# A change to a kernel

A Trainium2 kernel in raw Bass. Each change is traced through the code before it is run; then its result is given, and at the end why.

## The inputs

From the reference program:

~~~python
kernel_name = 'mk_conv_seq_d4_conv_nchw256_r4_f172ab'
~~~

The reference program's inputs, by name, type and shape:

~~~text
x: float32 [8, 64, 16, 16]
L0_conv_Wq: float32 [8, 64]
L0_conv_bq: float32 [8]
L0_conv_Wk: float32 [8, 64]
L0_conv_bk: float32 [8]
L0_conv_Wv: float32 [32, 64]
L0_conv_bv: float32 [32]
L0_conv_Wo: float32 [64, 32]
L0_conv_bo: float32 [64]
L0_conv_gamma: float32 [1]
L1_conv_Wq: float32 [8, 64]
L1_conv_bq: float32 [8]
L1_conv_Wk: float32 [8, 64]
L1_conv_bk: float32 [8]
L1_conv_Wv: float32 [64, 64]
L1_conv_bv: float32 [64]
L2_conv_gamma0: float32 [64]
L2_conv_beta0: float32 [64]
L2_conv_w0: float32 [64, 64, 3, 3]
L2_conv_gamma1: float32 [64]
L2_conv_beta1: float32 [64]
L2_conv_w1: float32 [64, 64, 3, 3]
L3_conv_weight: float32 [4, 4, 16]
L3_conv_bias: float32 [4, 16]
~~~

## The kernel

This version passes the check below. Parts that the changes do not touch are left out, as marked.

~~~python
from contextlib import ExitStack
import concourse.bass as bass
import numpy as np
from concourse import mybir
F32 = mybir.dt.float32
F16 = mybir.dt.float16
BF16 = mybir.dt.bfloat16
U32 = mybir.dt.uint32
ALU = mybir.AluOpType
ACT = mybir.ActivationFunctionType
AX = mybir.AxisListType
P = 128
B, C, H, W = 8, 64, 16, 16
G = 2
PAIRS = B // G
N = H * W
CH = N // P
FREE = PAIRS * N
LAYERS = 2
ITERS = LAYERS * PAIRS
CQ = C // 8
CV = C // 2
PARTS = ((0, 0), (0, 1), (1, 0), (1, 1), (0, 2), (2, 0), (1, 2), (2, 1))
SPLIT = 3
BLOCK = 32
PART_ROWS = (0, 64, 96)
TAPS = 9
WP = W + 2
HALF = 512
Q = 4
CJ = C // Q
NTOT = B * N
BN_EPS = 1e-5
M2 = 2
WARM = (4, 13, 2, 14, 3, 15)
WARM_START = (6, 1, 2)
WARM_ATTENTION = (1, 1, 4, 2)
E_SQUARE_MIN = 1e-37
FP16_ROOM = 128.0
(P_BQK0, P_BQK1, P_GAMMA, P_BO, P_BV0, P_BV1, P_BNG0, P_BNB0, P_BNG1, P_BNB1,
 P_BIAS3) = range(11)
P_W3 = 11
P_COLS = P_W3 + Q * Q
K_ID = 0
K_MH = K_ID + P
K_FIRST = K_MH + 1
K_AVG = K_FIRST
K_DIF = K_AVG + P
K_REP = K_DIF + P
K_ONES = K_REP + P
K_MASKJ = K_ONES + P
K_HOT = K_MASKJ + C
K_EXPO = K_HOT + Q
K_EPSN = K_EXPO + Q
K_OWN = K_EPSN + C
K_COLS = K_OWN + G * P
A_P0, A_V0, A_O0, A_P1, A_V1 = (P * n for n in range(5))
A_COLS = 5 * P
def constants():
    part = np.arange(P)
    same_c = part[:, None] % C == part[None, :] % C
    same_g = part[:, None] // C == part[None, :] // C
    k = np.zeros((P, K_COLS), np.float32)
    k[:, K_ID:K_ID + P] = np.eye(P)
    k[:, K_AVG:K_AVG + P] = 0.5 * same_c
    k[:, K_DIF:K_DIF + P] = np.where(same_c, np.where(same_g, 0.5, -0.5), 0)
    k[:, K_REP:K_REP + P] = (part[:, None] % CJ == part[None, :] % CJ) / NTOT
    k[:, K_ONES:K_ONES + P] = 1.0 / (P * C * TAPS)
    k[:, K_MASKJ:K_MASKJ + C] = part[:, None] % CJ == part[None, :C] % CJ
    k[:, K_HOT:K_HOT + Q] = (part[:, None] % C) // CJ == np.arange(Q)
    k[:, K_EXPO] = -0.5
    k[:, K_EXPO + 1:K_EXPO + Q] = -0.5 * k[:, K_HOT + 1:K_HOT + Q]
    k[:C, K_EPSN:K_EPSN + C] = BN_EPS * NTOT * np.eye(C)
    k[:, K_MH] = -0.5
    for g in range(G):
        k[:, K_OWN + g * P:K_OWN + (g + 1) * P] = same_c * (part[:, None] // C == g)
    return k
def selectors():
    out = np.zeros((P, 3, P), np.float16)
    out[:, 0] = np.eye(P)
    for g in range(G):
        for n, pair in enumerate(PARTS):
            for o in range(2):
                for ch in range(CQ):
                    row = PART_ROWS[pair[o]] + (o * G + g) * CQ + ch
                    out[row, 1 + o, g * C + n * CQ + ch] = 1.0
    return out
def build(nc, x, attn_w, params, consts, select, conv_w, out):
    with ExitStack() as ctx:
        def sb(name, shape, dt=F32):
            return ctx.enter_context(nc.sbuf_tensor(name, shape, dt))
        def sem(name):
            return ctx.enter_context(nc.semaphore(name))
# ... lines 94 to 96 left out
        kst = sb("kst", [P, K_COLS])
        half = sb("half", [P, 3, P], F16)
# ... lines 99 to 103 left out
        qk = sb("qk", [P, ITERS, 2, N], BF16)
        vt = sb("vt", [P, 2, CH, P])
        negmax = sb("negmax", [P, 2, G * CH])
        total = sb("total", [P, 2, G * CH])
        lntot = sb("lntot", [P, 2, G * CH])
        shift = sb("shift", [P, 2, CH, P])
        shift_t = sb("shift_t", [P, 2, N], BF16)
        ones16 = sb("ones16", [P, P], BF16)
        probs = sb("probs", [P, 2, G, CH, N])
        stats = [sb(f"stats{n}", [P, 6 * k]) for n, k in ((0, PAIRS), (1, PAIRS), (2, 1))]
        mv = [sb(f"mv{n}", [P, 2]) for n in range(3)]
        npre = sb("npre", [P, 1])
        nxm = sb("nxm", [P, 1])
        nscale = sb("nscale", [P, 1])
        rstd = [sb(f"rstd{n}", [P, 1]) for n in range(2)]
        bn_s = [sb(f"bn_s{n}", [P, 1]) for n in range(2)]
        bn_b = [sb(f"bn_b{n}", [P, 1]) for n in range(2)]
        bn_t = [sb(f"bn_t{n}", [P, 8]) for n in range(2)]
        sign = [sb(f"sign{n}", [P, TAPS, C]) for n in range(2)]
        taps = [sb(f"taps{n}", [P, TAPS, C], BF16) for n in range(2)]
        wabs = [sb(f"wabs{n}", [P, 1]) for n in range(2)]
        esq, einv, eps1 = (sb(name, [P, 1]) for name in ("esq", "einv", "eps1"))
        emean = sb("emean", [P, 2])
        z0 = [sb(f"z0{n}", [P, N]) for n in range(2)]
        act32 = sb("act32", [P, FREE])
        base = sb("base", [P, N])
        conv_in = [[sb(f"conv_in{n}{g}", [P, PAIRS, H + 2, WP], F16) for g in range(G)] for n in range(2)]
# ... lines 131 to 135 left out
        cov_q = sb("cov_q", [P, Q, Q])
# ... lines 137 to 154 left out
        banks = [ctx.enter_context(nc.psum_tensor(f"bank{n}", [P, HALF], F32)) for n in range(8)]
# ... lines 156 to 158 left out
        pb_conv = [[banks[n] for n in ns] for ns in ((0, 1, 4, 5), (6, 7, 2, 0))]
        pb_small = banks[3]
        pb_e = banks[5]
        pb_yt = banks[4:6]
        pb_gram = banks[1]
        pb_out = pb_conv[1]
        pb_warm = banks[6]
        pb_q = banks[0]
        pb_mean = banks[7]
        R_COL = 8
        pb_bias = banks[4]
        pb_means = banks[2]
        x_in = [sem(f"x_in{n}") for n in range(PAIRS)]
        p0_in, vo0_in, aw1_in = sem("p0_in"), sem("vo0_in"), sem("aw1_in")
        prm_in, id_in, half_in, kst_in = sem("prm_in"), sem("id_in"), sem("half_in"), sem("kst_in")
        cw_in = [sem(f"cw_in{n}") for n in range(2)]
        pads_set = sem("pads_set")
        wv0_mm, wv0_set, const0_set = sem("wv0_mm"), sem("wv0_set"), sem("const0_set")
        gbo_set = sem("gbo_set")
# ... lines 178 to 184 left out
        rows_mm, rows_out = sem("rows_mm"), sem("rows_out")
        shift_set, ones16_set = sem("shift_set"), sem("ones16_set")
        pow2_out = sem("pow2_out")
        t_mm, exp_out = sem("t_mm"), sem("exp_out")
        pv_mm, x_out = sem("pv_mm"), sem("x_out")
        dve_step, w3_set = sem("dve_step"), sem("w3_set")
        sign_out, taps_out = sem("sign_out"), sem("taps_out")
        wabs_out, e_mm = sem("wabs_out"), sem("e_mm")
        bn_v, pivot_set = sem("bn_v"), sem("pivot_set")
        comb_mm = sem("comb_mm")
        stats0_raw, stats0_out, eps1_set = sem("stats0_raw"), sem("stats0_out"), sem("eps1_set")
        var_out, rstd_out = sem("var_out"), sem("rstd_out")
        scale_out, shift0_set = sem("scale_out"), sem("shift0_set")
        shift_part, eps_set = sem("shift_part"), sem("eps_set")
        act_out, hi0_out, hi1_out = sem("act_out"), sem("hi0_out"), sem("hi1_out")
        hi1_dve = sem("hi1_dve")
        lo0_out, lo1_out, lo1_first = sem("lo0_out"), sem("lo1_out"), sem("lo1_first")
        conv_mm, stats_out, z0_out = sem("conv_mm"), sem("stats_out"), sem("z0_out")
        base_out, last_stats, x_last = sem("base_out"), sem("last_stats"), sem("x_last")
        yc_out, pre_out, xc_out = sem("yc_out"), sem("pre_out"), sem("xc_out")
        yt_mm, yt_out = sem("yt_mm"), sem("yt_out")
        gram_mm, cov_out, cov_mm = sem("gram_mm"), sem("cov_out"), sem("cov_mm")
        sum_mm, zc_out = sem("sum_mm"), sem("zc_out")
        sum_out, means_mm = sem("sum_out"), sem("means_mm")
        pivot_out, root_out, root2_out, piv_out = sem("pivot_out"), sem("root_out"), sem("root2_out"), sem("piv_out")
# ... lines 210 to 215 left out
        def x_of(i):
            lay, b = divmod(i, PAIRS)
            return xs[lay][:, b * N:(b + 1) * N]
        def wait_x(eng, i):
            if i < PAIRS:
                eng.wait_ge(x_in[i], 16)
            else:
                eng.wait_ge(x_out, i - PAIRS + 1)
        def mixed(i):
            return pb_pv[:, 0:N] if i < ITERS - 1 else pb_v[:, 0:N]
        def lanes(g):
            return slice(g * C, (g + 1) * C)
        def quarter(q):
            return slice(q * N, (q + 1) * N)
        def proj(i):
            return (banks[7] if i in (1, 3) else pb_pv)[:, N:2 * N]
        def bias_of(i):
            return P_BQK0 if i < PAIRS else P_BQK1
        def tops(t):
            return t.bitcast(BF16)[:, 1::2]
        def shifts_of(i, part):
            return shift[:, i % 2].rearrange("p u (g c) -> p g u c", g=G)[:, :, :, part]
        def shift_tops(i, part):
            view = shift[:, i % 2].bitcast(BF16)
            return view.rearrange("p u (g c) -> p g u c", g=G)[:, :, :, 2 * part + 1]
        def padded(t, rows, q):
            return t[rows, q, 1:H + 1, 1:W + 1]
        def img(ap):
            return ap.rearrange("p (r w) -> p r w", r=H)
        @block.sync
        def _(sp):
            sp.dma_start(xs[0][:, quarter(0)], x[:, quarter(0)]).then_inc(x_in[0], 16)
            sp.dma_start(prm[:], params).then_inc(prm_in, 16)
            sp.dma_start(xs[0][:, quarter(1)], x[:, quarter(1)]).then_inc(x_in[1], 16)
            sp.dma_start(half[:], select).then_inc(half_in, 16)
            for b in range(2, PAIRS):
                sp.dma_start(xs[0][:, quarter(b)], x[:, quarter(b)]).then_inc(x_in[b], 16)
            sp.dma_start(aw[:, A_P1:], attn_w[:, A_P1:]).then_inc(aw1_in, 16)
            sp.dma_start(kst[:, 0:K_FIRST], consts[:, 0:K_FIRST]).then_inc(id_in, 16)
            for n in range(2):
                sp.dma_start(cw[n][:], conv_w[n].rearrange("p (t c) -> p t c", t=TAPS)).then_inc(cw_in[n], 16)
            sp.dma_start(kst[:, K_FIRST:], consts[:, K_FIRST:]).then_inc(kst_in, 16)
            for k in range(2):
                sp.wait_ge(res_act, k + 1)
# ... lines 260 to 264 left out
        def _(pool):
# ... lines 266 to 269 left out
            def later_parts(i):
                pool.wait_ge(part0_out, i + 1)
                pool.wait_ge(part2_out, i)
                some = cut[PART_ROWS[1]:P, i]
                nc.gpsimd.tensor_tensor(some, some, tops(some), ALU.subtract).then_inc(part1_out, 1)
                pool.wait_ge(part1_out, i + 1)
                some = cut[PART_ROWS[2]:P, i]
                nc.gpsimd.tensor_tensor(some, some, tops(some), ALU.subtract).then_inc(part2_out, 1)
            def shifts(i):
                pool.wait_ge(ln_out, i + 1)
                pool.wait_ge(part2_out, 2 if i == 0 else min(max(i + 2, PAIRS), ITERS))
                if i == 0:
                    pool.wait_ge(shift_set, 1)
# ... lines 283 to 299 left out
            for i in range(ITERS - 1):
# ... lines 301 to 304 left out
                if 1 <= i < len(zeroed):
                    pool.wait_ge(part2_out, min(max(i + 4, PAIRS), ITERS))
                    nc.gpsimd.memset(zeroed[i], 0).then_inc(pads_set, 1)
                    pool.wait_ge(pads_set, i + 1)
            pool.wait_ge(prm_in, 16)
            pool.wait_ge(x_out, PAIRS)
            nc.gpsimd.tensor_scalar(base[:], x_of(ITERS - 1), prm[:, P_BV1:P_BV1 + 1], 1.0,
                                    ALU.add, ALU.mult).then_inc(base_out, 1)
            pool.wait_ge(base_out, 1)
            pool.wait_ge(id_in, 16)
            mh = kst[:, K_MH:K_MH + 1]
            for n in range(2):
                pool.wait_ge(sign_out, n + 1)
                pool.wait_ge(pow2_out, n + 1)
                nc.gpsimd.tensor_scalar(taps[n][:], sign[n][:], bn_t[n][:, 2:3], 1.0,
                                        ALU.mult, ALU.mult).then_inc(taps_out, 1)
            for n in range(2):
                pool.wait_ge(var_out, n + 1)
                if n == 1:
                    pool.wait_ge(lo1_out, PAIRS - 1)
                nc.gpsimd.tensor_tensor(rstd[n][:], mv[n][:, 1:2], mh, ALU.pow).then_inc(rstd_out, 1)
                pool.wait_ge(rstd_out, n + 1)
                pool.wait_ge(z0_out, n + 1)
                nc.gpsimd.tensor_tensor(bn_s[n][:], bn_t[n][:, 4:5], rstd[n][:], ALU.mult).then_inc(scale_out, 1)
                pool.wait_ge(scale_out, n + 1)
                nc.gpsimd.tensor_tensor(bn_b[n][:], mv[n][:, 0:1], bn_s[n][:], ALU.mult).then_inc(shift_part, 1)
                pool.wait_ge(shift_part, n + 1)
                nc.gpsimd.tensor_tensor(bn_b[n][:], bn_t[n][:, 5:6], bn_b[n][:], ALU.subtract).then_inc(shift0_set, 1)
                pool.wait_ge(shift0_set, n + 1)
                for q in range(1, PAIRS):
                    pool.wait_ge(act_out, n * (PAIRS - 1) + q)
                    if q == 1:
                        pool.wait_ge(hi1_dve, n + 1)
                    else:
                        pool.wait_ge(hi1_out, n * (PAIRS - 1) + q)
                    nc.gpsimd.tensor_tensor(padded(conv_in[n][1], lanes(0), q), img(act32[lanes(1), quarter(q)]),
                                            padded(conv_in[n][1], lanes(1), q), ALU.subtract).then_inc(lo1_out, 1)
            pool.wait_ge(lo1_out, 2 * (PAIRS - 1))
            expo = [kst[:, K_EXPO + q:K_EXPO + q + 1] for q in range(Q)]
            pivot = tt[:].rearrange("p i r -> p (i r)")[:, ::2 * Q + 1]
            pool.wait_ge(pivot_out, 1)
            nc.gpsimd.tensor_tensor(root[:], pivot[:, 0:2], kst[:, K_EXPO:K_EXPO + 2], ALU.pow).then_inc(root_out, 1)
            pool.wait_ge(root_out, 1)
            pool.wait_ge(pivot_out, 2)
# ... lines 349 to 353 left out
        def _(act):
# ... lines 355 to 358 left out
            def value_weights():
                nc.scalar.activation(gbo[:], prm[:, P_BO:P_BO + 1], ACT.Identity,
                                     scale=prm[:, P_GAMMA:P_GAMMA + 1]).then_inc(gbo_set, 1)
                act.wait_ge(wv0_mm, 1)
                nc.scalar.activation(wv0[:], pb_e[:, 0:P], ACT.Identity,
                                     scale=prm[:, P_GAMMA:P_GAMMA + 1]).then_inc(wv0_set, 1)
                act.wait_ge(gbo_set, 1)
                nc.scalar.activation(const0[:], pb_e[:, P:P + 1], ACT.Identity, scale=prm[:, P_GAMMA:P_GAMMA + 1],
                                     bias=gbo[:]).then_inc(const0_set, 1)
            def totals(i, g):
                if i >= 2:
                    act.wait_ge(shift_out, i - 1)
                act.wait_ge(max_out, 2 * i + g + 1)
                for t in range(CH):
                    n = g * CH + t
                    part = pb_s[(2 * i + g) % 3][:, t * N:(t + 1) * N]
                    nc.scalar.activation(part, part, ACT.Exp,
                                         bias=negmax[:, i % 2, n:n + 1],
                                         accum_out=total[:, i % 2, n:n + 1]).then_inc(total_out, 1)
                if g == 1:
                    act.wait_ge(total_out, 4 * i + 4)
                    nc.scalar.activation(lntot[:, i % 2, :], total[:, i % 2, :], ACT.Ln).then_inc(ln_out, 1)
            def exps(i):
                if i >= 2:
                    act.wait_ge(pv_mm, i - 1)
                for g in range(G):
                    act.wait_ge(t_mm, 2 * i + g + 1)
                    nc.scalar.activation(probs[:, i % 2, g], pb_t[g][:].rearrange("p (t n) -> p t n", t=CH),
                                         ACT.Exp).then_inc(exp_out, 1)
            def shift_rows(i):
                act.wait_ge(rows_mm, i + 1)
                if i >= 2:
                    act.wait_ge(t_mm, 2 * (i - 1))
                nc.scalar.activation(shift_t[:, i % 2, :], pb_rows, ACT.Identity).then_inc(rows_out, 1)
            value_weights()
            totals(0, 0)
# ... lines 395 to 405 left out
                if i + 1 < ITERS:
                    shift_rows(i + 1)
            for n in range(2):
                act.wait_ge(cw_in[n], 16)
                nc.scalar.activation(sign[n][:], cw[n][:], ACT.Sign).then_inc(sign_out, 1)
            act.wait_ge(last_stats, 1)
            nc.scalar.activation(xs[LAYERS][:, quarter(PAIRS - 1)], mixed(ITERS - 1), ACT.Identity).then_inc(x_last, 1)
            act.wait_ge(x_last, 1)
            for n in range(2):
                act.wait_ge(rstd_out, n + 1)
                act.wait_ge(z0_out, n + 1)
                act.wait_ge(pads_set, 4)
                beta = bn_t[n][:, 5:6]
                for g, hi_out in enumerate((hi0_out, hi1_out)):
                    rows = lanes(g)
                    nc.scalar.activation(padded(conv_in[n][g], rows, 0), img(z0[n][rows]), ACT.Relu,
                                         scale=rstd[n][rows], bias=beta[rows]).then_inc(hi_out, 1)
                act.wait_ge(shift0_set, n + 1)
                for q in range(1, PAIRS):
                    src = xs[LAYERS][:, quarter(q)] if n == 0 else pb_conv[0][q][:, 0:N]
                    if n == 1:
                        act.wait_ge(lo0_out, q + 1)
                        act.wait_ge(lo1_out, q)
                    nc.scalar.activation(act32[:, quarter(q)], src, ACT.Relu, scale=bn_s[n][:],
                                         bias=bn_b[n][:]).then_inc(act_out, 1)
                    if q >= 2:
                        rows = lanes(1)
                        nc.scalar.activation(padded(conv_in[n][1], rows, q), img(src[rows]), ACT.Relu,
                                             scale=bn_s[n][rows], bias=bn_b[n][rows]).then_inc(hi1_out, 1)
            act.wait_ge(comb_mm, 3)
            act.wait_ge(pivot_set, 2)
            nc.scalar.activation(npre[:], pb_small[:, 0:1], ACT.Identity, scale=nscale[:],
                                 bias=nxm[:]).then_inc(pre_out, 1)
            act.wait_ge(pre_out, 1)
            for q in range(PAIRS):
                nc.scalar.activation(xc[:, quarter(q)], xs[LAYERS][:, quarter(q)], ACT.Identity,
                                     bias=npre[:]).then_inc(xc_out, 1)
            for q in range(PAIRS):
                act.wait_ge(yt_mm, q + 1)
                nc.scalar.activation(yt[:, 2 * q:2 * q + 2],
                                     pb_yt[q % 2][:, 0:2 * P].rearrange("p (k g c) -> p k g c", k=2, g=G),
                                     ACT.Identity).then_inc(yt_out, 1)
            act.wait_ge(sum_mm, 1)
            nc.scalar.activation(dmean[:], pb_bias[:, 0:1], ACT.Identity, scale=-2.0 / NTOT).then_inc(dmean_out, 1)
            act.wait_ge(dmean_out, 1)
            for q in range(2):
                nc.scalar.activation(zc[:, quarter(q)], yc[:, quarter(q)], ACT.Identity,
                                     bias=dmean[:]).then_inc(zc_out, 1)
            act.wait_ge(root_out, 1)
            for n in range(2):
                if n:
                    act.wait_ge(hot_out, 1)
                nc.scalar.activation(hot01[n][:], hot01[0][:] if n else hot, ACT.Identity,
                                     scale=root[:, n:n + 1]).then_inc(hot_out, 1)
            for q in range(2, PAIRS):
                nc.scalar.activation(zc[:, quarter(q)], yc[:, quarter(q)], ACT.Identity,
                                     bias=dmean[:]).then_inc(zc_out, 1)
            for k in range(0, PAIRS, 2):
                act.wait_ge(fin_mm, k + 1)
                nc.scalar.activation(res[:, k], pb_out[k][:, 0:N], ACT.Identity,
                                     bias=prm[:, P_BIAS3:P_BIAS3 + 1]).then_inc(res_act, 1)
        @block.tensor
        def _(pe):
            mm = nc.tensor.matmul
            ident = kst[:, K_ID:K_ID + P]
            def value_weights():
                pe.wait_ge(vo0_in, 16)
                pe.wait_ge(prm_in, 16)
                mm(pb_e[:, 0:P], aw[0:C, A_V0:A_V0 + P], aw[0:C, A_O0:A_O0 + P], start=True, stop=True)
                mm(pb_e[:, P:P + 1], aw[0:C, A_O0:A_O0 + P], prm[0:C, P_BV0:P_BV0 + 1],
                   start=True, stop=True).then_inc(wv0_mm, 1)
            one = nc.const_aps.tensor(1.0, (P, 1), BF16)
            filler, filled = one.to_broadcast([P, P]), one.to_broadcast([P, HALF])
            def keep_warm(count, bank=pb_warm):
                for _ in range(count):
                    mm(bank[:], filler, filled, start=True, stop=True)
            def project(i):
                wait_x(pe, i)
                if i in (0, PAIRS):
                    pe.wait_ge(p0_in if i == 0 else aw1_in, 16)
                if i >= 2:
                    pe.wait_ge(part0_out, i - 1 if i < PAIRS else i)
                w = A_P0 if i < PAIRS else A_P1
                mm(proj(i), aw[:, w:w + P], x_of(i), start=True, stop=True).then_inc(proj_mm, 1)
            def replicate(i):
                pe.wait_ge(part2_out, i + 1)
                if i == 0:
                    pe.wait_ge(half_in, 16)
                else:
                    pe.wait_ge(qk_out, i)
                for o in range(2):
                    last = mm(pb_rep[:, o * N:(o + 1) * N], half[:, 1 + o, :], tops(cut[:, i]), start=True, stop=True)
                last.then_inc(rep_mm, 1)
            def values(i):
                if i >= PAIRS:
# ... lines 501 to 507 left out
                for t in range(CH):
                    last = mm(pb_v[:, t * P:(t + 1) * P], x_of(i)[:, t * P:(t + 1) * P], wv,
                              start=True, stop=True)
                last.then_inc(v_mm, 1)
            def scores(i):
                pe.wait_ge(qk_out, i + 1)
# ... lines 514 to 543 left out
            def shifts_to_rows(i):
                pe.wait_ge(shift_out, i + 1)
                pe.wait_ge(v_out, i + 1)
                tops = shift[:, i % 2].bitcast(BF16)
                for u in range(CH):
                    last = mm(pb_rows[:, u * P:(u + 1) * P], tops[:, u, 1::2], half[:, 0, :], start=True, stop=True)
                last.then_inc(rows_mm, 1)
            def mix(i):
# ... lines 552 to 561 left out
                for g in range(G):
                    pe.wait_ge(exp_out, 2 * i + g + 1)
                    for t in range(CH):
                        last = mm(mixed(i)[g * C:(g + 1) * C], vt[:, i % 2, t, g * C:(g + 1) * C],
                                  probs[:, i % 2, g, t, :], start=(t == 0 and i < ITERS - 1), stop=(t == CH - 1),
                                  skip_group_check=(i == ITERS - 1))
                last.then_inc(pv_mm, 1)
            keep_warm(WARM_START[0], pb_t[0])
            project(0)
# ... lines 571 to 603 left out
            def combine(n, some):
                for g in range(G):
                    last = mm(pb_small[:, (PAIRS * g + some.start) * 6:(PAIRS * g + some.stop) * 6],
                              kst[:, K_OWN + g * P:K_OWN + (g + 1) * P],
                              stats[n][:, some.start * 6:some.stop * 6], start=True, stop=True)
                if some.stop == PAIRS:
                    last.then_inc(comb_mm, 1)
            def conv_taps(n, q, some):
                for k in some:
                    dy, dx = divmod(k, 3)
                    for g in range(G):
                        last = mm(img(pb_conv[n][q][lanes(g), 0:N]), taps[n][:, k, :],
                                  conv_in[n][g][:, q, dy:dy + H, dx:dx + W],
                                  start=(k == 0), stop=(k == TAPS - 1))
                if k == TAPS - 1:
                    last.then_inc(conv_mm, 1)
            def inputs_ready(n, q):
                pe.wait_ge(lo0_out, n * PAIRS + q + 1)
                if q == 0:
                    pe.wait_ge(lo1_first, n + 1)
                else:
                    pe.wait_ge(lo1_out, n * (PAIRS - 1) + q)
            def conv(n, q):
                inputs_ready(n, q)
                conv_taps(n, q, range(TAPS))
            def transposed(q):
                pe.wait_ge(yc_out, q + 1)
                if q >= 2:
                    pe.wait_ge(yt_out, q - 1)
                for k in range(2):
                    col = (2 * q + k) * P
                    last = nc.tensor.transpose(pb_yt[q % 2][:, k * P:(k + 1) * P], yc[:, col:col + P], ident)
                last.then_inc(yt_mm, 1)
            def gram(q):
                pe.wait_ge(yt_out, q + 1)
                for k in range(2 * q, 2 * q + 2):
                    for g in range(G):
                        last = mm(pb_gram[lanes(g), 0:C], yt[:, k, g, 0:C], yt[:, k, g, :],
                                  start=(g == 1 and k == 0), stop=(k == FREE // P - 1), skip_group_check=True)
                if q == PAIRS - 1:
                    last.then_inc(gram_mm, 1)
            pe.wait_ge(kst_in, 16)
            pe.wait_ge(wabs_out, 2)
            for n in range(2):
                last = mm(pb_mean[:, n:n + 1], kst[:, K_ONES:K_ONES + P], wabs[n][:],
                          start=True, stop=True)
            last.then_inc(e_mm, 1)
            pe.wait_ge(x_out, ITERS - 1)
            pe.wait_ge(stats0_out, PAIRS - 1)
# ... lines 653 to 655 left out
            keep_warm(WARM[1], pb_q)
            pe.wait_ge(taps_out, 1)
            pe.wait_ge(x_last, 1)
            for q in range(PAIRS):
                conv(0, q)
            pe.wait_ge(eps1_set, 1)
            pe.wait_ge(stats_out, PAIRS - 1)
            combine(1, range(PAIRS - 1))
            pe.wait_ge(stats_out, PAIRS)
            combine(1, range(PAIRS - 1, PAIRS))
            keep_warm(WARM[3])
            pe.wait_ge(taps_out, 2)
            conv(1, 0)
            conv(1, 1)
            pe.wait_ge(bn_v, 1)
            mm(pb_small[:, 0:1], kst[:, K_AVG:K_AVG + P], mv[2][:, 0:1], start=True, stop=True).then_inc(comb_mm, 1)
            conv(1, 2)
            mm(pb_gram[lanes(0), 0:C], kst[0:C, K_ID:K_ID + C], kst[0:C, K_EPSN:K_EPSN + C],
               start=True, stop=False, skip_group_check=True)
            inputs_ready(1, PAIRS - 1)
            conv_taps(1, PAIRS - 1, range(0, 4))
            transposed(0)
            conv_taps(1, PAIRS - 1, range(4, TAPS))
            transposed(1)
            transposed(2)
            gram(0)
            transposed(3)
            gram(1)
            gram(2)
            gram(3)
            keep_warm(WARM[4])
            pe.wait_ge(sum_out, 1)
            mm(pb_means[:, 0:Q], kst[:, K_REP:K_REP + P], sum_q[:], start=True, stop=True).then_inc(means_mm, 1)
            mm(pb_bias[:, 0:1], kst[:, K_AVG:K_AVG + P], sum_all[:], start=True, stop=True).then_inc(sum_mm, 1)
            pe.wait_ge(cov_out, 1)
            mm(pb_small[:, R_COL:R_COL + Q * Q], kst[:, K_REP:K_REP + P],
               cov_q[:].rearrange("p i r -> p (i r)"), start=True, stop=True).then_inc(cov_mm, 1)
            keep_warm(WARM[5])
            pe.wait_ge(fw_out, 1)
            weights = final_w[:].rearrange("p q j -> p (q j)")
            for k in range(0, PAIRS, 2):
                pe.wait_ge(zc_out, k + 2)
                for g in range(G):
                    for half_out in range(2):
                        last = mm(pb_out[k + g][lanes(half_out), 0:N], weights[lanes(g)],
                                  zc[lanes(g), quarter(k + half_out)], start=True, stop=True)
                    last.then_inc(fin_mm, 1)
        @block.vector
        def _(dve):
            ve = nc.vector
            steps = [0]
            def step(ins):
                ins.then_inc(dve_step, 1)
                steps[0] += 1
                dve.wait_ge(dve_step, steps[0])
            dve.wait_ge(prm_in, 16)
            def power_of_two(n):
                t, col = bn_t[n], (P_BNG0, P_BNG1)[n]
                step(ve.tensor_reduce(t[:, 0:1], prm[:, col:col + 2], AX.X, ALU.max, apply_absolute_value=True))
                step(ve.tensor_scalar(t[:, 1:2], t[:, 0:1], 1e-30, 1.0 / FP16_ROOM, ALU.max, ALU.mult))
                step(ve.tensor_scalar(t[:, 2:3].bitcast(U32), t[:, 1:2].bitcast(U32), 0x7F800000, None,
                                      ALU.bitwise_and))
                ve.reciprocal(t[:, 3:4], t[:, 2:3]).then_inc(pow2_out, 1)
                dve.wait_ge(pow2_out, n + 1)
                step(ve.tensor_scalar(t[:, 4:6], prm[:, col:col + 2], t[:, 3:4], None, ALU.mult))
            def weight_sum(n):
                dve.wait_ge(cw_in[n], 16)
                ve.tensor_reduce(wabs[n][:], cw[n][:], AX.XY, ALU.add,
                                 apply_absolute_value=True).then_inc(wabs_out, 1)
            def maxima(i, g):
                if i >= 2:
                    dve.wait_ge(shift_out, i - 1)
                dve.wait_ge(s_mm, 2 * i + g + 1)
                ve.tensor_reduce(negmax[:, i % 2, g * CH:(g + 1) * CH],
                                 pb_s[(2 * i + g) % 3][:].rearrange("p (t n) -> p t n", t=CH),
                                 AX.X, ALU.max, negate=True).then_inc(max_out, 1)
            def first_parts(i):
                dve.wait_ge(proj_mm, i + 1)
                bias = bias_of(i)
                ve.tensor_scalar(cut[:, i], proj(i), prm[:, bias:bias + 1], None, ALU.add).then_inc(part0_out, 1)
            def later_parts(i):
                dve.wait_ge(part0_out, i + 1)
                some = cut[PART_ROWS[1]:P, i]
                ve.tensor_tensor(some, some, tops(some), ALU.subtract).then_inc(part1_out, 1)
                dve.wait_ge(part1_out, i + 1)
                some = cut[PART_ROWS[2]:P, i]
                ve.tensor_tensor(some, some, tops(some), ALU.subtract).then_inc(part2_out, 1)
            def queries_keys(i):
                dve.wait_ge(rep_mm, i + 1)
                ve.tensor_copy(qk[:, i].rearrange("p o n -> p (o n)"), pb_rep[:]).then_inc(qk_out, 1)
            def values_out(i):
                dve.wait_ge(v_mm, i + 1)
                if i >= 2:
                    dve.wait_ge(pv_mm, i - 1)
                ve.tensor_copy(vt[:, i % 2],
                               pb_v[:, 0:CH * P].rearrange("p (t c) -> p t c", t=CH)).then_inc(v_out, 1)
            def add_shortcut(i):
                lay, b = divmod(i, PAIRS)
                dve.wait_ge(pv_mm, i + 1)
                if i == 0:
                    dve.wait_ge(const0_set, 1)
                const = const0[:] if lay == 0 else prm[:, P_BV1:P_BV1 + 1]
                cols = slice(b * N, (b + 1) * N)
                ve.scalar_tensor_tensor(xs[lay + 1][:, cols], mixed(i), const, xs[lay][:, cols],
                                        ALU.add, ALU.add).then_inc(x_out, 1)
            def statistics(b):
                dve.wait_ge(x_out, ITERS - PAIRS + b + 1)
                some = stats[0][:, 6 * b:6 * b + 6]
                ve.bn_stats(some, xs[LAYERS][:, b * N:(b + 1) * N]).then_inc(stats0_out if b else stats0_raw, 1)
                if b == 0:
                    dve.wait_ge(stats0_raw, 1)
                    ve.tensor_scalar(some[:, M2:M2 + 1], some[:, M2:M2 + 1], BN_EPS * PAIRS * N, None,
                                     ALU.add).then_inc(stats0_out, 1)
# ... lines 769 to 802 left out
            dve.wait_ge(pv_mm, ITERS)
            ve.bn_stats(stats[0][:, 6 * 3:], mixed(ITERS - 1)).then_inc(last_stats, 1)
            dve.wait_ge(last_stats, 1)
            dve.wait_ge(kst_in, 16)
            def first_inputs(n):
                if n == 1:
                    dve.wait_ge(lo1_first, 1)
                step(ve.tensor_scalar(act32[:, quarter(0)], z0[n][:], rstd[n][:], bn_t[n][:, 5:6],
                                      ALU.mult, ALU.add))
                for g, (hi_out, lo_out) in enumerate(((hi0_out, lo0_out), (hi1_out, lo1_first))):
                    dve.wait_ge(hi_out, n * (PAIRS, PAIRS - 1)[g] + 1)
                    ve.scalar_tensor_tensor(padded(conv_in[n][g], lanes(1 - g), 0),
                                            img(act32[lanes(g), quarter(0)]), 0.0,
                                            padded(conv_in[n][g], lanes(g), 0),
                                            ALU.max, ALU.subtract).then_inc(lo_out, 1)
            def high_parts(n, q):
                dve.wait_ge(act_out, n * (PAIRS - 1) + q)
                if q == 1:
                    ve.tensor_copy(padded(conv_in[n][1], lanes(1), q),
                                   img(act32[lanes(1), quarter(q)])).then_inc(hi1_dve, 1)
                ve.tensor_copy(padded(conv_in[n][0], lanes(0), q),
                               img(act32[lanes(0), quarter(q)])).then_inc(hi0_out, 1)
            def low_part(n, q):
                dve.wait_ge(hi0_out, n * PAIRS + q + 1)
                ve.tensor_tensor(padded(conv_in[n][0], lanes(1), q), img(act32[lanes(0), quarter(q)]),
                                 padded(conv_in[n][0], lanes(0), q), ALU.subtract).then_inc(lo0_out, 1)
            def conv0_statistics(q):
                dve.wait_ge(conv_mm, q + 1)
                ve.bn_stats(stats[1][:, 6 * q:6 * q + 6], pb_conv[0][q][:, 0:N]).then_inc(stats_out, 1)
            for n in range(2):
                if n == 0:
                    dve.wait_ge(e_mm, 1)
                    step(ve.tensor_copy(emean[:], pb_mean[:, 0:2]))
                    step(ve.tensor_tensor(esq[:], emean[:, 0:1], emean[:, 0:1], ALU.mult))
                dve.wait_ge(comb_mm, n + 1)
                ve.bn_aggr(mv[n][:], pb_small[:, 0:2 * 6 * PAIRS]).then_inc(var_out, 1)
                dve.wait_ge(var_out, n + 1)
                t = bn_t[n]
                src = xs[LAYERS][:, quarter(0)] if n == 0 else pb_conv[0][0][:, 0:N]
                ve.tensor_scalar(z0[n][:], src, mv[n][:, 0:1], bn_t[n][:, 4:5], ALU.subtract,
                                 ALU.mult).then_inc(z0_out, 1)
                dve.wait_ge(rstd_out, n + 1)
                dve.wait_ge(z0_out, n + 1)
                dve.wait_ge(pads_set, 4)
                first_inputs(n)
                high_parts(n, 1)
                low_part(n, 1)
                if n == 0:
# ... lines 851 to 853 left out
                    conv0_statistics(0)
                    step(ve.reciprocal(einv[:], esq[:]))
                    high_parts(0, 3)
                    low_part(0, 3)
                    step(ve.tensor_scalar(eps1[:], einv[:], BN_EPS * PAIRS * N, None, ALU.mult))
                    dve.wait_ge(stats_out, 1)
                    ve.tensor_tensor(stats[1][:, M2:M2 + 1], stats[1][:, M2:M2 + 1], eps1[:],
                                     ALU.add).then_inc(eps1_set, 1)
                    conv0_statistics(1)
                    ve.tensor_scalar(nscale[:], emean[:, 1:2], -1.0, None, ALU.mult).then_inc(pivot_set, 1)
                    ve.tensor_scalar(nxm[:], mv[0][:, 0:1], -1.0, None, ALU.mult).then_inc(pivot_set, 1)
                    conv0_statistics(2)
                    conv0_statistics(3)
                else:
                    high_parts(1, 2)
                    dve.wait_ge(conv_mm, PAIRS + 1)
                    step(ve.bn_stats(stats[2][:], pb_conv[1][0][:, 0:N]))
                    ve.bn_aggr(mv[2][:], stats[2][:]).then_inc(bn_v, 1)
                    low_part(1, 2)
                    high_parts(1, 3)
                    low_part(1, 3)
            for q in range(PAIRS):
                dve.wait_ge(conv_mm, PAIRS + q + 1)
                dve.wait_ge(xc_out, q + 1)
                ve.scalar_tensor_tensor(yc[:, quarter(q)], pb_conv[1][q][:, 0:N], emean[:, 1:2],
                                        xc[:, quarter(q)], ALU.mult, ALU.add,
                                        accum_out=sums[:, q:q + 1]).then_inc(yc_out, 1)
            dve.wait_ge(yc_out, PAIRS)
            step(ve.tensor_reduce(sum_all[:], sums[:], AX.X, ALU.add))
            ve.tensor_scalar(sum_q[:], hot, sum_all[:], None, ALU.mult).then_inc(sum_out, 1)
            dve.wait_ge(gram_mm, 1)
            step(ve.tensor_tensor(gmask[:].rearrange("p q j -> p (q j)"), pb_gram[:, 0:C],
                                  kst[:, K_MASKJ:K_MASKJ + C], ALU.mult))
            step(ve.tensor_reduce(cov[:, 0:Q], gmask[:], AX.X, ALU.add))
            ve.tensor_tensor(cov_q[:], cov[:].unsqueeze(1).to_broadcast([P, Q, Q]),
                             hot.unsqueeze(2).to_broadcast([P, Q, Q]),
                             ALU.mult).then_inc(cov_out, 1)
            dve.wait_ge(means_mm, 1)
            step(ve.tensor_copy(means[:], pb_means[:, 0:Q]))
            step(ve.tensor_tensor(dd[:], means[:].unsqueeze(2).to_broadcast([P, Q, Q]),
                                  means[:].unsqueeze(1).to_broadcast([P, Q, Q]), ALU.mult))
            dve.wait_ge(cov_mm, 1)
            dve.wait_ge(w3_set, 1)
            rep = pb_small[:, R_COL:R_COL + Q * Q].rearrange("p (i r) -> p i r", i=Q)
            step(ve.tensor_tensor(tt[:, :, 0:Q], rep, dd[:], ALU.subtract))
            def products(j):
                left, cols = Q - 1 - j, 2 * Q - 1 - j
                row = tt[:, j:j + 1, j + 1:].to_broadcast([P, left, cols])
                lij = tt[:, j, j + 1:Q].unsqueeze(2).to_broadcast([P, left, cols])
                return tt[:, j + 1:, j + 1:], upd[:, j + 1:, j + 1:], row, lij
            below, some, row, lij = products(0)
            step(ve.tensor_tensor(some, row, lij, ALU.mult))
            ve.scalar_tensor_tensor(below, below, tt[:, 0, 0:1], some,
                                    ALU.mult, ALU.subtract).then_inc(pivot_out, 1)
            for j in range(1, Q - 1):
                below, some, row, lij = products(j)
# ... lines 910 to 920 left out
            ve.scalar_tensor_tensor(final_w[:], kst[:, K_MASKJ:K_MASKJ + C].rearrange("p (q j) -> p q j", q=Q),
                                    piv[:], coef[:].unsqueeze(2).to_broadcast([P, Q, CJ]),
                                    ALU.mult, ALU.mult).then_inc(fw_out, 1)
            for k in range(1, PAIRS, 2):
                dve.wait_ge(fin_mm, k + 1)
                ve.tensor_scalar(res[:, k], pb_out[k][:, 0:N], prm[:, P_BIAS3:P_BIAS3 + 1], None,
                                 ALU.add).then_inc(res_dve, 1)
def kernel(**inputs):
# ... lines 929 to 931 left out
    def halves(m):
        return np.concatenate([m, m], axis=0)
    def diagonal(m, rows=C):
        out = np.zeros((P, P), m.dtype)
        out[0:m.shape[0], 0:m.shape[1]] = m
        out[rows:rows + m.shape[0], C:C + m.shape[1]] = m
        return out
    x = a["x"].reshape(G, PAIRS, C, N).transpose(0, 2, 1, 3).reshape(P, FREE)
    def projection(wq, wk):
        out = np.zeros((P, P // BLOCK, 2, G, CQ), wq.dtype)
        for g in range(G):
            rows = slice(g * C, (g + 1) * C)
            out[rows, :, 0, g] = wq.T[:, None, :]
            out[rows, :, 1, g] = wk.T[:, None, :]
        return out.reshape(P, P)
# ... lines 947 to 953 left out
        both = np.concatenate([a[f"L{lay}_conv_b{o}"] for o in "qqkk"])
# ... lines 955 to 971 left out
    t = {name: nc.dram_tensor(name, v.shape, mybir.dt.from_np(v.dtype), kind="ExternalInput").ap()
         for name, v in arrays.items()}
    out = nc.dram_tensor("out", (P, FREE), F32, kind="ExternalOutput").ap()
# ... lines 975 to 981 left out
~~~

## The check

Each version is built for the chip and then run in the instruction-level simulator with its race detector on. The run must end, and the outputs must be finite and agree with the reference within bounds. A version can fail by a data race, a semaphore race, a deadlock, NaN or inf, wrong values, a read of memory that it has not written, or a refusal by the build. The simulator fills memory that was never written with NaN and refuses most reads of bytes that still belong to an earlier tile.

## Change 1, to the kernel above

~~~diff
--- before.py
+++ after.py
@@ -32,7 +32,7 @@
 NTOT = B * N
 BN_EPS = 1e-5
 M2 = 2
-WARM = (4, 13, 2, 14, 3, 15)
+WARM = (4, 13, 2, 9, 3, 15)
 WARM_START = (6, 1, 2)
 WARM_ATTENTION = (1, 1, 4, 2)
 E_SQUARE_MIN = 1e-37
@@ -52,7 +52,7 @@
 K_HOT = K_MASKJ + C
 K_EXPO = K_HOT + Q
 K_EPSN = K_EXPO + Q
-K_OWN = K_EPSN + C
+K_OWN = K_EPSN + Q * Q
 K_COLS = K_OWN + G * P
 A_P0, A_V0, A_O0, A_P1, A_V1 = (P * n for n in range(5))
 A_COLS = 5 * P
@@ -70,7 +70,8 @@
     k[:, K_HOT:K_HOT + Q] = (part[:, None] % C) // CJ == np.arange(Q)
     k[:, K_EXPO] = -0.5
     k[:, K_EXPO + 1:K_EXPO + Q] = -0.5 * k[:, K_HOT + 1:K_HOT + Q]
-    k[:C, K_EPSN:K_EPSN + C] = BN_EPS * NTOT * np.eye(C)
+    k[:, K_EPSN:K_EPSN + Q * Q] = (BN_EPS * NTOT / G * k[:, K_HOT:K_HOT + Q, None]
+                                   * np.eye(Q)).reshape(P, Q * Q)
     k[:, K_MH] = -0.5
     for g in range(G):
         k[:, K_OWN + g * P:K_OWN + (g + 1) * P] = same_c * (part[:, None] // C == g)
@@ -110,9 +111,11 @@
         shift_t = sb("shift_t", [P, 2, N], BF16)
         ones16 = sb("ones16", [P, P], BF16)
         probs = sb("probs", [P, 2, G, CH, N])
-        stats = [sb(f"stats{n}", [P, 6 * k]) for n, k in ((0, PAIRS), (1, PAIRS), (2, 1))]
-        mv = [sb(f"mv{n}", [P, 2]) for n in range(3)]
+        stats = [sb(f"stats{n}", [P, 6 * k]) for n, k in ((0, PAIRS), (1, PAIRS))]
+        mv = [sb(f"mv{n}", [P, 2]) for n in range(2)]
         npre = sb("npre", [P, 1])
+        act_sum = sb("act_sum", [P, 1])
+        tap_all = sb("tap_all", [P, G, C])
         nxm = sb("nxm", [P, 1])
         nscale = sb("nscale", [P, 1])
         rstd = [sb(f"rstd{n}", [P, 1]) for n in range(2)]
@@ -165,7 +168,9 @@
         pb_warm = banks[6]
         pb_q = banks[0]
         pb_mean = banks[7]
-        R_COL = 8
+        R_COL = 64
+        pb_taps = banks[2][:, N:N + C]
+        pb_pivot = banks[1][:, N:N + 1]
         pb_bias = banks[4]
         pb_means = banks[2]
         x_in = [sem(f"x_in{n}") for n in range(PAIRS)]
@@ -191,13 +196,15 @@
         sign_out, taps_out = sem("sign_out"), sem("taps_out")
         wabs_out, e_mm = sem("wabs_out"), sem("e_mm")
         bn_v, pivot_set = sem("bn_v"), sem("pivot_set")
+        tap_mm, tap_sum_out = sem("tap_mm"), sem("tap_sum_out")
+        pivot_mm = sem("pivot_mm")
         comb_mm = sem("comb_mm")
         stats0_raw, stats0_out, eps1_set = sem("stats0_raw"), sem("stats0_out"), sem("eps1_set")
         var_out, rstd_out = sem("var_out"), sem("rstd_out")
         scale_out, shift0_set = sem("scale_out"), sem("shift0_set")
         shift_part, eps_set = sem("shift_part"), sem("eps_set")
         act_out, hi0_out, hi1_out = sem("act_out"), sem("hi0_out"), sem("hi1_out")
-        hi1_dve = sem("hi1_dve")
+        hi1_dve, hi1_first = sem("hi1_dve"), sem("hi1_first")
         lo0_out, lo1_out, lo1_first = sem("lo0_out"), sem("lo1_out"), sem("lo1_first")
         conv_mm, stats_out, z0_out = sem("conv_mm"), sem("stats_out"), sem("z0_out")
         base_out, last_stats, x_last = sem("base_out"), sem("last_stats"), sem("x_last")
@@ -336,7 +343,7 @@
                     if q == 1:
                         pool.wait_ge(hi1_dve, n + 1)
                     else:
-                        pool.wait_ge(hi1_out, n * (PAIRS - 1) + q)
+                        pool.wait_ge(hi1_out, n * (PAIRS - 2) + q - 1)
                     nc.gpsimd.tensor_tensor(padded(conv_in[n][1], lanes(0), q), img(act32[lanes(1), quarter(q)]),
                                             padded(conv_in[n][1], lanes(1), q), ALU.subtract).then_inc(lo1_out, 1)
             pool.wait_ge(lo1_out, 2 * (PAIRS - 1))
@@ -412,29 +419,36 @@
             nc.scalar.activation(xs[LAYERS][:, quarter(PAIRS - 1)], mixed(ITERS - 1), ACT.Identity).then_inc(x_last, 1)
             act.wait_ge(x_last, 1)
             for n in range(2):
+                if n == 1:
+                    act.wait_ge(tap_mm, 1)
+                    nc.scalar.activation(tap_all[:], pb_taps.unsqueeze(1).to_broadcast([P, G, C]),
+                                         ACT.Identity).then_inc(tap_sum_out, 1)
                 act.wait_ge(rstd_out, n + 1)
                 act.wait_ge(z0_out, n + 1)
                 act.wait_ge(pads_set, 4)
                 beta = bn_t[n][:, 5:6]
-                for g, hi_out in enumerate((hi0_out, hi1_out)):
-                    rows = lanes(g)
-                    nc.scalar.activation(padded(conv_in[n][g], rows, 0), img(z0[n][rows]), ACT.Relu,
-                                         scale=rstd[n][rows], bias=beta[rows]).then_inc(hi_out, 1)
+                rows = lanes(0)
+                nc.scalar.activation(padded(conv_in[n][0], rows, 0), img(z0[n][rows]), ACT.Relu,
+                                     scale=rstd[n][rows], bias=beta[rows]).then_inc(hi0_out, 1)
                 act.wait_ge(shift0_set, n + 1)
                 for q in range(1, PAIRS):
                     src = xs[LAYERS][:, quarter(q)] if n == 0 else pb_conv[0][q][:, 0:N]
                     if n == 1:
                         act.wait_ge(lo0_out, q + 1)
                         act.wait_ge(lo1_out, q)
-                    nc.scalar.activation(act32[:, quarter(q)], src, ACT.Relu, scale=bn_s[n][:],
-                                         bias=bn_b[n][:]).then_inc(act_out, 1)
-                    if q >= 2:
-                        rows = lanes(1)
-                        nc.scalar.activation(padded(conv_in[n][1], rows, q), img(src[rows]), ACT.Relu,
-                                             scale=bn_s[n][rows], bias=bn_b[n][rows]).then_inc(hi1_out, 1)
-            act.wait_ge(comb_mm, 3)
+                    if n == 1 and q == 1:
+                        nc.scalar.activation(act32[:, quarter(q)], src, ACT.Relu, scale=bn_s[n][:],
+                                             bias=bn_b[n][:], accum_out=act_sum[:]).then_inc(act_out, 1)
+                    else:
+                        nc.scalar.activation(act32[:, quarter(q)], src, ACT.Relu, scale=bn_s[n][:],
+                                             bias=bn_b[n][:]).then_inc(act_out, 1)
+                    g, hi_out = (0, hi0_out) if q == 1 else (1, hi1_out)
+                    rows = lanes(g)
+                    nc.scalar.activation(padded(conv_in[n][g], rows, q), img(src[rows]), ACT.Relu,
+                                         scale=bn_s[n][rows], bias=bn_b[n][rows]).then_inc(hi_out, 1)
+            act.wait_ge(pivot_mm, 1)
             act.wait_ge(pivot_set, 2)
-            nc.scalar.activation(npre[:], pb_small[:, 0:1], ACT.Identity, scale=nscale[:],
+            nc.scalar.activation(npre[:], pb_pivot, ACT.Identity, scale=nscale[:],
                                  bias=nxm[:]).then_inc(pre_out, 1)
             act.wait_ge(pre_out, 1)
             for q in range(PAIRS):
@@ -639,7 +653,7 @@
                 for k in range(2 * q, 2 * q + 2):
                     for g in range(G):
                         last = mm(pb_gram[lanes(g), 0:C], yt[:, k, g, 0:C], yt[:, k, g, :],
-                                  start=(g == 1 and k == 0), stop=(k == FREE // P - 1), skip_group_check=True)
+                                  start=(k == 0), stop=(k == FREE // P - 1), skip_group_check=True)
                 if q == PAIRS - 1:
                     last.then_inc(gram_mm, 1)
             pe.wait_ge(kst_in, 16)
@@ -663,24 +677,30 @@
             combine(1, range(PAIRS - 1))
             pe.wait_ge(stats_out, PAIRS)
             combine(1, range(PAIRS - 1, PAIRS))
+            pe.wait_ge(taps_out, 2)
+            for k in range(TAPS):
+                last = mm(pb_taps, half[:, 0, :], taps[1][:, k, :], start=(k == 0), stop=(k == TAPS - 1))
+            last.then_inc(tap_mm, 1)
             keep_warm(WARM[3])
-            pe.wait_ge(taps_out, 2)
+            pe.wait_ge(z0_out, 2)
+            mm(pb_small[:, R_COL:R_COL + Q * Q], kst[:, K_REP:K_REP + P], kst[:, K_EPSN:K_EPSN + Q * Q],
+               start=True, stop=False, skip_group_check=True)
             conv(1, 0)
+            pe.wait_ge(tap_sum_out, 1)
+            pe.wait_ge(act_out, PAIRS)
+            mm(pb_pivot, tap_all[:].rearrange("p g c -> p (g c)"), act_sum[:],
+               start=True, stop=True).then_inc(pivot_mm, 1)
             conv(1, 1)
-            pe.wait_ge(bn_v, 1)
-            mm(pb_small[:, 0:1], kst[:, K_AVG:K_AVG + P], mv[2][:, 0:1], start=True, stop=True).then_inc(comb_mm, 1)
             conv(1, 2)
-            mm(pb_gram[lanes(0), 0:C], kst[0:C, K_ID:K_ID + C], kst[0:C, K_EPSN:K_EPSN + C],
-               start=True, stop=False, skip_group_check=True)
             inputs_ready(1, PAIRS - 1)
-            conv_taps(1, PAIRS - 1, range(0, 4))
+            conv_taps(1, PAIRS - 1, range(0, 5))
             transposed(0)
-            conv_taps(1, PAIRS - 1, range(4, TAPS))
             transposed(1)
+            conv_taps(1, PAIRS - 1, range(5, TAPS))
+            gram(0)
             transposed(2)
-            gram(0)
+            gram(1)
             transposed(3)
-            gram(1)
             gram(2)
             gram(3)
             keep_warm(WARM[4])
@@ -689,7 +709,8 @@
             mm(pb_bias[:, 0:1], kst[:, K_AVG:K_AVG + P], sum_all[:], start=True, stop=True).then_inc(sum_mm, 1)
             pe.wait_ge(cov_out, 1)
             mm(pb_small[:, R_COL:R_COL + Q * Q], kst[:, K_REP:K_REP + P],
-               cov_q[:].rearrange("p i r -> p (i r)"), start=True, stop=True).then_inc(cov_mm, 1)
+               cov_q[:].rearrange("p i r -> p (i r)"), start=False, stop=True,
+               skip_group_check=True).then_inc(cov_mm, 1)
             keep_warm(WARM[5])
             pe.wait_ge(fw_out, 1)
             weights = final_w[:].rearrange("p q j -> p (q j)")
@@ -809,8 +830,10 @@
                     dve.wait_ge(lo1_first, 1)
                 step(ve.tensor_scalar(act32[:, quarter(0)], z0[n][:], rstd[n][:], bn_t[n][:, 5:6],
                                       ALU.mult, ALU.add))
-                for g, (hi_out, lo_out) in enumerate(((hi0_out, lo0_out), (hi1_out, lo1_first))):
-                    dve.wait_ge(hi_out, n * (PAIRS, PAIRS - 1)[g] + 1)
+                ve.tensor_scalar(padded(conv_in[n][1], lanes(1), 0), img(act32[lanes(1), quarter(0)]), 0.0, None,
+                                 ALU.max).then_inc(hi1_first, 1)
+                for g, done, lo_out in ((1, (hi1_first, n + 1), lo1_first), (0, (hi0_out, n * PAIRS + 1), lo0_out)):
+                    dve.wait_ge(*done)
                     ve.scalar_tensor_tensor(padded(conv_in[n][g], lanes(1 - g), 0),
                                             img(act32[lanes(g), quarter(0)]), 0.0,
                                             padded(conv_in[n][g], lanes(g), 0),
@@ -820,8 +843,9 @@
                 if q == 1:
                     ve.tensor_copy(padded(conv_in[n][1], lanes(1), q),
                                    img(act32[lanes(1), quarter(q)])).then_inc(hi1_dve, 1)
-                ve.tensor_copy(padded(conv_in[n][0], lanes(0), q),
-                               img(act32[lanes(0), quarter(q)])).then_inc(hi0_out, 1)
+                else:
+                    ve.tensor_copy(padded(conv_in[n][0], lanes(0), q),
+                                   img(act32[lanes(0), quarter(q)])).then_inc(hi0_out, 1)
             def low_part(n, q):
                 dve.wait_ge(hi0_out, n * PAIRS + q + 1)
                 ve.tensor_tensor(padded(conv_in[n][0], lanes(1), q), img(act32[lanes(0), quarter(q)]),
@@ -860,15 +884,12 @@
                     ve.tensor_tensor(stats[1][:, M2:M2 + 1], stats[1][:, M2:M2 + 1], eps1[:],
                                      ALU.add).then_inc(eps1_set, 1)
                     conv0_statistics(1)
-                    ve.tensor_scalar(nscale[:], emean[:, 1:2], -1.0, None, ALU.mult).then_inc(pivot_set, 1)
+                    ve.tensor_scalar(nscale[:], emean[:, 1:2], -1.0 / (G * N), None, ALU.mult).then_inc(pivot_set, 1)
                     ve.tensor_scalar(nxm[:], mv[0][:, 0:1], -1.0, None, ALU.mult).then_inc(pivot_set, 1)
                     conv0_statistics(2)
                     conv0_statistics(3)
                 else:
                     high_parts(1, 2)
-                    dve.wait_ge(conv_mm, PAIRS + 1)
-                    step(ve.bn_stats(stats[2][:], pb_conv[1][0][:, 0:N]))
-                    ve.bn_aggr(mv[2][:], stats[2][:]).then_inc(bn_v, 1)
                     low_part(1, 2)
                     high_parts(1, 3)
                     low_part(1, 3)
~~~

### Trace

1. Hunks in order.
 - `WARM[3]` goes from 14 to 9: fewer fillers in bank 6.
 - `K_EPSN` shrinks to `Q * Q` columns with new contents, moving `K_OWN` and `K_COLS`.
 - `stats[2]` and `mv[2]` go; `act_sum` and `tap_all` arrive.
 - `R_COL` goes from 8 to 64 in bank 3. `pb_taps` is bank 2, columns 256..319; `pb_pivot` is bank 1, column 256.
 - Semaphores `tap_mm`, `tap_sum_out`, `pivot_mm`, `hi1_first` are added.
 - The Pool wait on `hi1_out` has a new formula.
 - Act: `tap_all` copy, q=0 high part only for g=0, `accum_out` at n=1 q=1, a second activation at every q, npre from `pb_pivot`.
 - PE: gram start flags, tap sum, epsilon seed in bank 3, pivot matmul, new tail order, accumulating covariance.
 - DVE: q=0 high part of group 1, reversed low parts, no q=1 copy for group 0, new `nscale`, the `bn_v` block removed.

2. Epsilon constant. Is it the same quantity? `K_REP` sums eight partitions with equal `p % CJ`, divided by NTOT. For each q, two of them (one per g) carry `BN_EPS * NTOT / G` at entry (q,q). The sum is BN_EPS on the diagonal, which the old gram seed also gave. `k[:, K_HOT:K_HOT + Q, None] * np.eye(Q)` is [P,4,4], reshaped to 16 columns; all 128 rows are defined.

3. Bank 3 accumulation. The seed has `start=True, stop=False` at columns 64..79 and the covariance has `start=False`. By the Trainium skill's PSUM page, a first matmul clears bits over the bank and a later one adds where bits are set. Between the two, no printed matmul writes bank 3, since the old `pb_small[:, 0:1]` matmul is removed. The seed waits `z0_out >= 2`; DVE issues z0 for n=1 after waiting `var_out 2`, so its `bn_aggr` read of bank 3 has ended. The aggregate data are no longer needed.

4. Count `hi1_out`. Act adds one at q=2 and one at q=3 per n, so 1,2 then 3,4. Pool waits `n * 2 + q - 1`: 1,2,3,4. These match.

5. Count `hi0_out`, which has two engines. For n=0 Act supplies 1 (q=0) and 2 (q=1); `low_part(0, 1)` waits for 2 before DVE supplies 3 and 4. Could Act's fifth arrive before DVE's fourth? Act waits `z0_out >= 2`, and DVE reaches that z0 only after `low_part(0, 3)`, which waits for 4. For n=1: Act 5, `first_inputs` waits 5; Act 6, `low_part(1, 1)` waits 6; DVE 7 and 8. No mixing. Some lines around `high_parts(0, 2)` are left out.

6. q=0 on DVE. The `tensor_scalar` writes `conv_in[n][1]` lanes 64..127 from the same lanes of `act32` after a `step`, with `pads_set 4` waited. The low part waits `hi1_first >= n+1`, and PE waits `lo1_first`. With the order reversed, `lo1_first >= 1` no longer implies that the group 0 low part has read `act32` quarter 0 before n=1 overwrites it. Another chain does: `conv(0, 0)` waits `lo0_out 1`, then increments `conv_mm`, on which DVE waits in `conv0_statistics(0)`.

7. Tap sum. `mm(pb_taps, half[:, 0, :], taps[1][:, k, :], ...)` is an identity times nine taps, with `taps_out 2` waited; `half` was loaded long before. Act waits `tap_mm 1`, reads bank 2 and writes `tap_all`. PE waits `tap_sum_out 1` before the pivot, hence before `conv(1, 2)` writes bank 2. The pivot sums both groups and `nscale` divides by `G * N`. Edges are ignored, but a pivot is only a shift: `dmean` recentres afterwards. Shapes: lhsT [128,128], rhs [128,1], output [128,1], all fp32 and legal.

8. Bank 1 at the pivot. PE runs `pe.wait_ge(act_out, PAIRS)`, that is 4. At n=1, q=1 Act emits the fourth `act_out` with the activation that writes `act_sum`, its source `pb_conv[0][1][:, 0:N]`, which is `banks[1]`. The next Act instruction in the same trip is new: `padded(conv_in[n][g], rows, q)` from `img(src[rows])` with g=0, hence bank 1, partitions 0..63, columns 0..255. Its increment is `hi0_out` = 6. Does anything make PE wait for that read?
 - Before the pivot PE has waited `lo0_out >= 5` and `lo1_first >= 2` in `conv(1, 0)`, then `tap_sum_out 1` and `act_out 4`.
 - `lo0_out 5` follows from `hi0_out 5`, which is Act's q=0 write, ahead of q=1.
 - `hi0_out 6` reaches PE only through `low_part(1, 1)` and `lo0_out 6`, waited in `conv(1, 1)`, after the pivot.

 So the `pb_pivot` write (bank 1, column 256, all partitions) and Act's read (bank 1, quadrants 0 and 1) are unordered. The bytes are disjoint, but the PSUM page says that a TensorE write and a ScalarE read on one bank and quadrant collide whatever the columns. In the old version q=1 had no second read of bank 1.

9. Would timing hide it? `conv(1, 0)` is 18 matmuls started after DVE's q=0 work, so Act may often be finished. That spacing is no dependency; a detector working on order sees the pair, while one looking only at bytes or overlap in time might not. The old code orders even a read against a read in one bank: Act waits `last_stats` before reading `mixed(ITERS - 1)`. This suggests that banks count.

10. Tail. `gram` with `start=(k == 0)` for both g writes separate lanes, hence separate quadrants. Its bank 1 writes follow `yt_out`, which follows `pre_out`, so the `pb_pivot` read has ended. `transposed(0)` writes bank 4 and `transposed(1)` bank 5; `inputs_ready(1, 3)` waits `lo1_out 6`, after Pool waited `hi1_out 4`, covering Act's double reads. Each transpose interrupts the open bank 0 group only from another bank.

11. Deadlock. Act waits `pivot_mm` after its q loop; PE needs `act_out 4`, which Act gives without PE's `conv(1, 1)`. `transposed(1)` needs `yc_out 2`, hence `conv_mm 6` and `xc_out 2`, both available. `gram(1)` needs `yt_out 2`. No cycle. The removed `bn_v` waits fed only the old pivot; the yc loop has its own `conv_mm` waits.

12. Weighing. Values, counts and seeding close. The one opening is step 8: the pivot matmul in bank 1 against the new q=1 activation reading bank 1. It is static, present on every run as a missing order, and the forecast is that the race detector reports it as a bank conflict. The reservation is that the columns are disjoint and the usual timing separates them.

Verdict before the run: it fails with a data race (chance of passing: 40 in 100).

### Result

The version failed with a data race.

~~~text
PsumBankConflict: PSUM bank conflict (core 0): PE WRITE(bank1) and the earlier Activation READ(bank1) both use PSUM bank 1, partitions 0-31, and nothing orders them: the earlier instruction is Activation instruction #83 and engine PE is only synchronized with Activation instructions through #82.
Prior Instruction I-425 : ACT Activation out=[dt.float16@conv_in10_set+343:[[1296, 64], [18, 16], [1, 16]]] in=[dt.float32@bank1_set:[[512, 64], [1, 256]], dt.float32@bn_b1_set:[[1, 64], [1, 1]], dt.float32@bn_s1_set:[[1, 64], [1, 1]], 0] func=ActivationFunctionType.Relu  update:S[hi0_out]++1
Current Instruction I-953 :  PE Matmult wait:S[act_out]>=4 out=[dt.float32@bank1_set+256:[[512, 128], [1, 1]]] in=[dt.float32@act_sum_set:[[1, 128], [1, 1]], dt.float32@tap_all_set:[[128, 128], [1, 128]]] start_tensor_calc=True stop_tensor_calc=True tile_size=(128, 128) tile_position=(0, 0)  update:S[pivot_mm]++1
~~~

## Trying a fix

Step 8 of the trace found this: the prior I-425, Activation #83, is the n=1, q=1 high part reading bank 1. Its `hi0_out` increment is the sixth, while I-953, the `pb_pivot` matmul, waits only for `act_out` 4, which reaches #82.

~~~diff
--- before.py
+++ after.py
@@ -689,4 +689,5 @@
             pe.wait_ge(tap_sum_out, 1)
             pe.wait_ge(act_out, PAIRS)
+            pe.wait_ge(hi0_out, PAIRS + 2)
             mm(pb_pivot, tap_all[:].rearrange("p g c -> p (g c)"), act_sum[:],
                start=True, stop=True).then_inc(pivot_mm, 1)
~~~

At `hi0_out` 6 the second bank 1 read has ended. Increments 1 to 4 belong to n=0, and 5 and 6 are Act's; DVE adds 7 only after `low_part(1, 1)` has waited for 6, so no later increment can stand in. Act reaches 6 without `pivot_mm` or `conv(1, 1)`, so no cycle forms. The act_out wait still covers `act_sum`. The remaining risk is a later fault, in the new tail or the accumulating covariance, that the stop at I-953 hid. Chance of passing: 86 in 100.

The patched version passed the check.

The run confirms that the added order removes the report and that no further fault shows in the simulator; the patched version was not run on a chip. The patch cures the fault. It gives up only the overlap of the pivot matmul with the new q=1 high part. The pivot could instead move between `conv(1, 1)` and `conv(1, 2)`, since `conv(1, 1)` already waits for `lo0_out` 6. The change's other hunks passed together, none alone.

## Why change 1 failed

The rule goes by bank and partitions, not bytes: the Trainium skill's PSUM page says that a TensorE write and a ScalarE access in one bank and quadrant collide, disjoint columns included. Before the change PE's next write to bank 1 was the gram seed after `conv(1, 2)`, behind `lo0_out` waits that covered Act's one q=1 read. On a chip an overlap can report `PSUM_COLLISION` and return wrong read data, which here would enter `conv_in[1][0]`. Whether the two overlap in time was not measured.

The trace in hindsight. The forecast was right, and step 8 decided it. Step 9's doubt, that a detector "looking only at bytes or overlap in time might not" see the pair, is settled by the message, which speaks of bank, partitions and missing order. Three counts hold when recounted: `hi1_out` 1 to 4 in step 4, the epsilon sum of two partitions in eight in step 2, and `conv_mm` 6 for `transposed(1)` in step 11. The check on `high_parts(0, 2)` in step 5 rested partly on left-out lines, and so does the try's statement that increments 1 to 4 of `hi0_out` belong to n=0. The trace named no second fault, and the pass of the patched version agrees with its closings of values, counts and deadlock in the simulator.

To carry over. When a change adds a second reader of a PSUM bank behind an instruction whose semaphore other engines use, check that every later access by another engine to that bank in a quadrant which the second reader uses, at any column, is ordered after the second reader's own increment, directly or through a chain of waits.
